# A change to a kernel

A Trainium2 kernel in raw Bass. Each change is traced through the code before it is run; then its result is given, and at the end why.

## The inputs

From the reference program:

~~~python
kernel_name = 'mk_early_fusion_d1_tok_img256_r4_0afba8'
~~~

The reference program's inputs, by name, type and shape:

~~~text
x: float32 [16, 1, 224, 224]
txt: float32 [16, 32, 64]
L0_tok_pe_w: float32 [64, 1, 4, 4]
L0_tok_pe_b: float32 [64]
L0_tok_pe_ng: float32 [64]
L0_tok_pe_nb: float32 [64]
L0_tok_n1g: float32 [2, 64]
L0_tok_n1b: float32 [2, 64]
L0_tok_qkv_w: float32 [2, 192, 64]
L0_tok_qkv_b: float32 [2, 192]
L0_tok_rpb: float32 [2, 169, 8]
L0_tok_proj_w: float32 [2, 64, 64]
L0_tok_proj_b: float32 [2, 64]
L0_tok_n2g: float32 [2, 64]
L0_tok_n2b: float32 [2, 64]
L0_tok_w1: float32 [2, 256, 64]
L0_tok_b1: float32 [2, 256]
L0_tok_w2: float32 [2, 64, 256]
L0_tok_b2: float32 [2, 64]
L0_attn_ln_g: float32 [64]
L0_attn_ln_b: float32 [64]
L0_attn_fwd_w_ih: float32 [192, 64]
L0_attn_fwd_w_hh: float32 [192, 64]
L0_attn_fwd_b_ih: float32 [192]
L0_attn_fwd_b_hh: float32 [192]
L0_attn_rev_w_ih: float32 [192, 64]
L0_attn_rev_w_hh: float32 [192, 64]
L0_attn_rev_b_ih: float32 [192]
L0_attn_rev_b_hh: float32 [192]
L0_attn_gate_w: float32 [64, 128]
L0_attn_gate_b: float32 [64]
L0_attn_out_w: float32 [64, 64]
L0_attn_out_b: float32 [64]
L0_ffn_router_w: float32 [8, 64]
L0_ffn_w1: float32 [8, 64, 64]
L0_ffn_b1: float32 [8, 64]
L0_ffn_w2: float32 [8, 64, 64]
L0_ffn_b2: float32 [8, 64]
~~~

## The kernel

This version passes the check below. Parts that the changes do not touch are left out, as marked.

~~~python
import concourse.bass as bass
from concourse import mybir
from contextlib import ExitStack
F32 = mybir.dt.float32
F16 = mybir.dt.float16
ACT = mybir.ActivationFunctionType
ALU = mybir.AluOpType
AX = mybir.AxisListType
NIMG, HB, C = 16, 8, 64
WS, GRID = 7, 56
SHIFT = WS // 2
NTOK = GRID * GRID
NTXT = 32
S = NTOK + NTXT
NW = GRID // WS
SC = WS * GRID
WT = WS * WS
NH, HD = 8, 8
KP = 64
EPS = 1e-5
LN_EXP = "natural_log_exp_and_others"
# ... lines 22 to 27 left out
def swin(nc, patches, wts, pew, vec, rpb, amask, hmask, consts, tok1, tok2):
    with ExitStack() as ctx:
        def sb(name, shape, dt=F32):
            return ctx.enter_context(nc.sbuf_tensor(name, shape, dt))
        def bank(name):
            return ctx.enter_context(nc.psum_tensor(name, [128, 512], F32))
# ... lines 34 to 39 left out
        ident = sb("ident", [128, 128])
        center = sb("center", [128, 128])
        mean = sb("mean", [128, 128])
        eps = sb("eps", [128, 1])
        rpb_l = sb("rpb_l", [128, 2, NH * WT])
        am = sb("am", [128, 4, NH * WT])
        bias = sb("bias", [128, 2, NH * WT])
        hm = sb("hm", [128, NH])
# ... lines 48 to 50 left out
        sq = [sb(f"sq{u}", [128, SC]) for u in (0, 1)]
        lnv = [sb(f"lnv{u}", [128, SC]) for u in (0, 1)]
        rs = [sb(f"rs{u}", [128, SC]) for u in (0, 1)]
        xn = [sb(f"xn{u}", [128, 512]) for u in (0, 1)]
# ... lines 55 to 59 left out
        R, RP = 4, 6
# ... lines 61 to 71 left out
        T = [bank(f"T{u}") for u in (0, 1)]
# ... lines 73 to 77 left out
        loaded = [sem(f"loaded{u}") for u in (0, 1)]
# ... lines 79 to 84 left out
        centered = {k: sem(f"centered_{k}") for k in "p12"}
        squared = {k: sem(f"squared_{k}") for k in "p12"}
        var_ready = {k: sem(f"var_ready_{k}") for k in "p12"}
        log_ready = {k: sem(f"log_ready_{k}") for k in "p12"}
        rstd_ready = {k: sem(f"rstd_ready_{k}") for k in "p12"}
        normed = {k: sem(f"normed_{k}") for k in "12"}
# ... lines 91 to 93 left out
        scores, biased, max_ready, shifted = sem("scores"), sem("biased"), sem("max_ready"), sem("shifted")
        exps, sum_ready, rcp_ready, probs = sem("exps"), sem("sum_ready"), sem("rcp_ready"), sem("probs")
# ... lines 96 to 98 left out
        up_done, gelu_done, down_done = sem("up_done"), sem("gelu_done"), sem("down_done")
# ... lines 100 to 102 left out
        def steps(eng, body, between=None):
# ... lines 104 to 127 left out
        def _(sp):
# ... lines 129 to 133 left out
            def ends(layer, s, q, u, wraps):
                head = (WS - SHIFT) * GRID
                base = (q * 2 + u) * NTOK
# ... lines 137 to 139 left out
            def body(layer, s, q, wraps):
                n = layer * NS + s * 4 + q
                for u in (0, 1):
                    sp.wait_ge(x_free, n * 2 + u + 1)
                    src, dst = (patches, px[u]) if layer == 0 else (tok1, x[u])
                    for at, c0, c1 in ends(0, s, q, u, False) if layer == 0 else ends(1, s, q, u, wraps):
                        sp.dma_start(dst[:, c0:c1], src[:, bass.ds(at, c1 - c0)]).then_inc(loaded[u], 16)
                for u in (0, 1):
                    sp.wait_ge(x_free, n * 2 + u + 3)
                    out = tok1 if layer == 0 else tok2
                    for at, c0, c1 in ends(layer, s, q, u, wraps):
                        sp.dma_start(out[:, bass.ds(at, c1 - c0)], xo[u][:, c0:c1]).then_inc(stored[u], 16)
# ... lines 152 to 159 left out
        def _(pe):
            mm = nc.tensor.matmul
# ... lines 162 to 181 left out
            def body(layer, s, q, wraps):
                n = layer * NS + s * 4 + q
                m = n * 2
                W = lambda blk: w[:, layer, blk, :]
# ... lines 186 to 250 left out
        def _(act):
            A = nc.scalar.activation
# ... lines 253 to 262 left out
            def body(layer, s, q, wraps):
# ... lines 264 to 313 left out
        def _(pool):
            TT = nc.gpsimd.tensor_tensor
            def body(layer, s, q, wraps):
                n = layer * NS + s * 4 + q
                m = n * 2
                for i in range(16 + PROB_LAG):
                    if i < 16:
                        pool.wait_ge(max_ready, m * 8 + i + 1)
                        TT(s2[i % R][:], s1[i % R][:], mx[i % R][:].unsqueeze(2).broadcast_to([128, NH, WT]),
                           ALU.subtract).then_inc(shifted, 1)
                    if i >= PROB_LAG:
                        j = i - PROB_LAG
                        if j >= RP:
                            pool.wait_ge(transposed, m * 8 + j - RP + 1)
                        pool.wait_ge(rcp_ready, m * 8 + j + 1)
                        TT(pn[j % RP][:, :, 0:WT], ex[j % R][:], rc[j % R][:].unsqueeze(2).broadcast_to([128, NH, WT]),
                           ALU.mult).then_inc(probs, 1)
# ... lines 331 to 333 left out
        def _(dve):
# ... lines 335 to 341 left out
            for l in (0, 1):
                V.tensor_tensor(vf[:, l, 0:3], G[l][:, 0:3], v[:, l * LV + QB:l * LV + VB + 1], ALU.add)
                last = V.tensor_tensor(vf[:, l, 4:8], G[l][:, 4:8], v[:, l * LV + B1:l * LV + B1 + 4], ALU.add)
# ... lines 345 to 358 left out
            def body(layer, s, q, wraps):
# ... lines 360 to 371 left out
                for u in (0, 1):
                    dve.wait_ge(rstd_ready["1"], m + u + 1)
                    for (a, w0, nw, c0, c1), (b, *_) in zip(windowed(G[u][:, 0:SC], layer), windowed(rs[u][:], layer)):
                        last = V.tensor_tensor(window_cols(xn[u], w0, nw, c0, c1), a, b, ALU.mult)
                    last.then_inc(normed["1"], 1)
                def blockdiag(i):
# ... lines 378 to 380 left out
                    V.scalar_tensor_tensor(kbd[i % 2][:], G[u][:, a * WT:(a + 1) * WT].unsqueeze(1).broadcast_to([128, NH, WT]),
                                           vf[:, layer, 1:2], hm[:].unsqueeze(2).broadcast_to([128, NH, WT]),
                                           ALU.add, ALU.mult).then_inc(kbd_ready, 1)
                blockdiag(0)
                for i in range(16 + SUM_LAG):
                    if i < 15:
                        blockdiag(i + 1)
                    if i < 16:
                        dve.wait_ge(scores, m * 8 + i + 1)
                        V.tensor_tensor(s1[i % R][:].rearrange("p h k -> p (h k)"), P[i % 2][:, 0:NH * WT],
                                        bias[:, 1 if i % 8 == NW - 1 else 0, :], ALU.add).then_inc(biased, 1)
                        dve.wait_ge(biased, m * 8 + i + 1)
                        V.tensor_reduce(mx[i % R][:], s1[i % R][:], AX.X, ALU.max).then_inc(max_ready, 1)
                    if i >= SUM_LAG:
                        j = i - SUM_LAG
                        dve.wait_ge(exps, m * 8 + j + 1)
                        V.tensor_reduce(sm[j % R][:], ex[j % R][:], AX.X, ALU.add).then_inc(sum_ready, 1)
                        dve.wait_ge(sum_ready, m * 8 + j + 1)
                        V.reciprocal(rc[j % R][:], sm[j % R][:]).then_inc(rcp_ready, 1)
                for u in (0, 1):
                    dve.wait_ge(proj_biased, m + u + 1)
                    for a, w0, nw, c0, c1 in windowed(x[u][:], layer):
                        last = V.tensor_tensor(a, window_cols(lnv[u], w0, nw, c0, c1), a, ALU.add)
                    last.then_inc(res_added, 1)
                for u in (0, 1):
                    dve.wait_ge(rstd_ready["2"], m + u + 1)
                    V.tensor_tensor(xn[u][:, 0:SC], G[u][:, 0:SC], rs[u][:], ALU.mult).then_inc(normed["2"], 1)
                for u in (0, 1):
                    dve.wait_ge(down_done, m + u + 1)
                    dve.wait_ge(stored[u], n * 32 + 1)
                    V.scalar_tensor_tensor(xo[u][:], O[u][:, 0:SC], col(layer * LV + B2), x[u][:],
                                           ALU.add, ALU.add).then_inc(x_free, 1)
            def between(k):
                dve.wait_ge(x_free, 2 * (NS if k == 0 else NS + 4 * (NW - 1)) + 2)
                for c in (0, 1):
                    last = V.tensor_tensor(bias[:, c, :], rpb_l[:, 1, :], am[:, 2 * k + c, :], ALU.add)
# ... lines 417 to 424 left out
def prepare(nc, consts, tok, txt, xparts, resid):
    Q = 4
    with ExitStack() as ctx:
# ... lines 428 to 431 left out
        center, mean = sb("center", [128, 128]), sb("mean", [128, 128])
        eps = sb("eps", [128, 2])
        each = lambda name, dt=F32: [sb(f"{name}{u}", [128, ROW], dt) for u in range(Q)]
        x, sq, l1, l2, r1, r2, xs, res = (each(k) for k in ("x", "sq", "l1", "l2", "r1", "r2", "xs", "res"))
# ... lines 436 to 439 left out
        loaded = [sem(f"loaded{u}") for u in range(Q)]
        stored = [sem(f"stored{u}") for u in range(Q)]
        centered, squared, var_ready, logs, rstd, hi, full, norm1, done = (
            sem(k) for k in ("centered", "squared", "var_ready", "logs", "rstd", "hi", "full", "norm1", "done"))
# ... lines 444 to 453 left out
        def _(sp):
            sp.dma_start(center[:], consts[1]).then_inc(consts_loaded, 16)
            sp.dma_start(mean[:], consts[2]).then_inc(consts_loaded, 16)
            rows = tok.rearrange("p (b t) -> p b t", b=HB)
            def load(tile, u, nt):
                src = rows[:, :, bass.ds(tile * GRID, nt)] if nt == GRID else txt.rearrange("p (b t) -> p b t", b=HB)
                sp.dma_start(x[u][:, 0:HB * nt].rearrange("p (b t) -> p b t", b=HB), src).then_inc(loaded[u], 16)
            def store(tile, u, nt):
                sp.wait_ge(done, tile + 1)
                at = bass.ds(tile * ROW, HB * nt)
                for dst, t in ((xparts[0], xa[u]), (xparts[1], xb[u]), (resid, res[u])):
                    sp.dma_start(dst[:, at], t[:, 0:HB * nt]).then_inc(stored[u], 16)
# ... lines 466 to 476 left out
            for u in range(Q):
                sp.wait_ge(stored[u], 48 * (GRID // Q + (u == 0)) + 1)
        @block.tensor
        def _(pe):
            pe.wait_ge(consts_loaded, 32)
            def body(n, us, nt):
                m, w = n * Q, HB * nt
                for u in us:
                    pe.wait_ge(loaded[u], 16 * n + 16)
                    nc.tensor.matmul(G[u][:, 0:w], center[:], x[u][:, 0:w], start=True, stop=True).then_inc(centered, 1)
                for u in us:
                    pe.wait_ge(squared, m + u + 1)
                    nc.tensor.matmul(O[u][:, 0:w], mean[:], sq[u][:, 0:w], start=True, stop=True).then_inc(var_ready, 1)
            tiles(pe, body)
        @block.scalar
        def _(act):
            A = nc.scalar.activation
            act.wait_ge(ready, 1)
            act.preload_act_table_set(LN_EXP)
            def body(n, us, nt):
                m, w = n * Q, HB * nt
                for u in us:
                    act.wait_ge(centered, m + u + 1)
                    A(sq[u][:, 0:w], G[u][:, 0:w], ACT.Square).then_inc(squared, 1)
                for u in us:
                    act.wait_ge(var_ready, m + u + 1)
                    A(l1[u][:, 0:w], O[u][:, 0:w], ACT.Ln, bias=eps[:, 0:1])
                    A(l2[u][:, 0:w], O[u][:, 0:w], ACT.Ln, bias=eps[:, 1:2], scale=1.0 + EPS).then_inc(logs, 1)
                    act.wait_ge(logs, m + u + 1)
                    A(r1[u][:, 0:w], l1[u][:, 0:w], ACT.Exp, scale=-0.5)
                    A(r2[u][:, 0:w], l2[u][:, 0:w], ACT.Exp, scale=-0.5).then_inc(rstd, 1)
            tiles(act, body)
        @block.vector
        def _(dve):
# ... lines 511 to 515 left out
            V.memset(res[0][:], 0.0).then_inc(ready, 1)
            dve.wait_ge(ready, 1)
            def body(n, us, nt):
                m = n * Q
                for u in us:
                    dve.wait_ge(rstd, m + u + 1)
                    dve.wait_ge(stored[u], n * 48 + 1)
                    c = by_image(G[u], nt)
                    V.scalar_tensor_tensor(by_token(xa[u], nt), c, HSCALE, by_image(r2[u], nt), ALU.mult, ALU.mult).then_inc(hi, 1)
                    V.scalar_tensor_tensor(by_token(xs[u], nt), c, HSCALE, by_image(r2[u], nt), ALU.mult, ALU.mult).then_inc(full, 1)
                    V.tensor_tensor(by_token(l1[u], nt), c, by_image(r1[u], nt), ALU.mult).then_inc(norm1, 1)
                    dve.wait_ge(full, m + u + 1)
                    V.tensor_tensor(xb[u][:, 0:HB * nt], xs[u][:, 0:HB * nt], xa[u][:, 0:HB * nt], ALU.subtract)
                    dve.wait_ge(norm1, m + u + 1)
                    V.tensor_tensor(by_token(res[u], nt), by_token(l1[u], nt), by_image(x[u], nt), ALU.add).then_inc(done, 1)
            tiles(dve, body)
def gru(nc, consts, wih, whh, gvec, xparts, hist):
    B, T = NIMG, T16
    with ExitStack() as ctx:
# ... lines 535 to 541 left out
        ident = sb("ident", [128, 128])
        ident_s = sb("ident_s", [128, 128], F16)
        bias = sb("bias", [128, 4])
# ... lines 545 to 576 left out
        def _(sp):
            for dst, src in ((wi[:].rearrange("p a b c -> p (a b c)"), wih), (flat(wh[:]), whh), (vecs[:], gvec),
                             (ident[:], consts[0])):
                sp.dma_start(dst, src).then_inc(weights_loaded, 16)
            def load(k, u):
                for p in (0, 1):
                    sp.dma_start(flat(x[:, u, 0, p]), xparts[p][:, bass.ds(k * (T * HB), T * HB)]).then_inc(x_loaded[u], 16)
                    sp.dma_start(flat(x[:, u, 1, p]), xparts[p][:, bass.ds((NBLK - 1 - k) * (T * HB), T * HB)])\
                        .then_inc(x_loaded[u], 16)
            load(0, 0)
            load(1, 1)
            def body(i, first, last):
                for u in (0, 1):
                    k = i * 2 + u
                    sp.wait_ge(h_ready, (k + 1) * T)
                    sp.dma_start(hist[:, bass.ds(k * (T * B), T * B)], flat(h[:, u])).then_inc(h_stored, 16)
                    if not last:
                        load(k + 2, u)
            blocks(sp, body)
            sp.wait_ge(h_stored, 16 * NBLK)
        PROJ = [(g, d, half, w, p) for g in range(3) for d in (0, 1) for half in (0, 1)
                for w, p in ((wi1, 0), (wi2, 0), (wi1, 1))]
        @block.tensor
        def _(pe):
            def mm(dst, a, b, start=False):
                return nc.tensor.matmul(dst, a, b, start=start, stop=True, skip_group_check=True)
# ... lines 603 to 613 left out
            def project(u, i):
                g, d, half, w, p = PROJ[i]
# ... lines 616 to 632 left out
            mm(NX[0][:, 0, :, 0], wh1[:, 2, :], zero[:]).then_inc(nh_ready, 1)
            def body(i, first, last):
                for u in (0, 1):
                    k = i * 2 + u
                    more = not (last and u == 1)
                    for j in range(T):
                        s = k * T + j
                        if more and j == 0:
                            pe.wait_ge(x_loaded[1 - u], (i + 1 + u) * 64)
                            set_biases(1 - u)
                        if more and j > 0:
                            for q in range(3 * (j - 1), min(3 * j, len(PROJ))):
                                project(1 - u, q)
                        if more or j < T - 1:
                            to = (u, j + 1) if j < T - 1 else (1 - u, 0)
                            pe.wait_ge(zh1_ready, s + 1)
                            state(zh1, *to, low=False)
                            pe.wait_ge(zh2_ready, s + 1)
                            state(zh2, *to, low=True)
                            pe.wait_ge(zn1_ready, s + 1)
                            state(zn1, *to, low=False)
                            pe.wait_ge(zn2_ready, s + 1)
                            state(zn2, *to, low=True, last=True)
            blocks(pe, body)
        @block.scalar
        def _(act):
            unscale = 1.0 / (HSCALE * WSCALE)
            def body(i, first, last):
                for u in (0, 1):
                    for j in range(T):
                        s = (i * 2 + u) * T + j
                        act.wait_ge(gates_ready, s + 1)
                        nc.scalar.activation(rz[:, :, :, 1], RZ[u][:, :, j, :], ACT.Sigmoid, scale=unscale).then_inc(rz_ready, 1)
                        act.wait_ge(rz_ready, s + 1)
                        nc.scalar.activation(omz[:], rz[:, 1, :, 1], ACT.Identity, scale=-HSCALE, bias=one_s[:])
                        act.wait_ge(pre_n_ready, s + 1)
                        nc.scalar.activation(n_[:], pre_n[:, :, 1], ACT.Tanh, scale=unscale).then_inc(n_ready, 1)
            blocks(act, body)
        @block.vector
        def _(dve):
# ... lines 673 to 690 left out
            for half in (0, 1):
                r = slice(C * half, C * half + C)
                chain(V.tensor_copy(wi1[r, half], wi_f[r]))
                chain(V.tensor_tensor(wi2[r, half], wi_f[r], wi1[r, half], ALU.subtract))
            chain(V.tensor_copy(wh1[:], wh[:]))
            chain(V.tensor_tensor(wh2[:], wh[:], wh1[:], ALU.subtract))
            for q in (0, 1):
                chain(V.tensor_scalar(bias_f[:, q, :], bias_f[:, q, :], bias[:, q:q + 1], None, ALU.add))
            side = flat(bias_f[:, 2:4]).rearrange("p (c e) -> p c e", e=2)
            for e, q in ((0, 3), (1, 2)):
                chain(V.tensor_scalar(side[:, :, e], side[:, :, e], bias[:, q:q + 1], None, ALU.add))
            chain(V.tensor_copy(bias1[:], bias_f[:]))
            V.tensor_tensor(bias2[:], bias_f[:], bias1[:], ALU.subtract).then_inc(ready, 1)
            def body(i, first, last):
                for u in (0, 1):
                    k = i * 2 + u
                    for j in range(T):
# ... lines 708 to 711 left out
                        V.tensor_tensor_scan(pre_n[:].rearrange("p b e -> p (b e)"), rz[:, 0].rearrange("p b e -> p (b e)"),
                                             NX[u][:, j].rearrange("p b e -> p (b e)"), 0.0, ALU.mult, ALU.add)\
                            .then_inc(pre_n_ready, 1)
                        if not (first and s == 0):
                            dve.wait_ge(h_ready, s)
                        V.tensor_tensor(zh1[:], rz[:, 1, :, 1], before, ALU.mult).then_inc(zh1_ready, 1)
                        V.tensor_tensor(zh[:], rz[:, 1, :, 1], before, ALU.mult).then_inc(zh_ready, 1)
                        dve.wait_ge(zh_ready, s + 1)
                        V.tensor_tensor(zh2[:], zh[:], zh1[:], ALU.subtract).then_inc(zh2_ready, 1)
                        dve.wait_ge(n_ready, s + 1)
                        V.tensor_tensor(zn1[:], n_[:], omz[:], ALU.mult).then_inc(zn1_ready, 1)
                        V.tensor_tensor(zn[:], n_[:], omz[:], ALU.mult).then_inc(zn_ready, 1)
                        dve.wait_ge(zn_ready, s + 1)
                        V.tensor_tensor(zn2[:], zn[:], zn1[:], ALU.subtract).then_inc(zn2_ready, 1)
                        if j == 0 and not first:
                            dve.wait_ge(h_stored, 16 * (k - 1))
                        V.tensor_tensor(h[:, u, j], zn[:], zh[:], ALU.add).then_inc(h_ready, 1)
            blocks(dve, body)
NE = 8
TT = 48
TC = TT * HB
CH = TC // 128
MSTEP = S // TT // 2
MV_OB, MV_GB, MV_B1 = 0, 1, 2
def mixture(nc, consts, gru_w, out_w, router, wexp, b2w, sel_c, mvec, low_c, rank_c, hist, resid, out):
    with ExitStack() as ctx:
        def sb(name, shape, dt=F32):
            return ctx.enter_context(nc.sbuf_tensor("m_" + name, shape, dt))
        def sem(name):
            return ctx.enter_context(nc.semaphore("m_" + name))
        def bank(name):
            return ctx.enter_context(nc.psum_tensor("m_" + name, [128, 512], F32))
        two = lambda name, shape: [sb(f"{name}{u}", shape) for u in (0, 1)]
        ident, center, mean = sb("ident", [128, 128]), sb("center", [128, 128]), sb("mean", [128, 128])
        gw = sb("gw", [128, 3, C])
        ow, rw, we = sb("ow", [128, 128]), sb("rw", [128, 2 * NE]), sb("we", [128, NE, 2, 128])
        bw, sel = sb("bw", [2 * NE, 128]), sb("sel", [2 * NE, NE, 128])
        mv, low, rank_at = sb("mv", [128, 10]), sb("low", [128, NE, NE]), sb("rank_at", [128, NE])
# ... lines 750 to 765 stand in the diff
                 "based routed logits_kept max_ready less_max beat_ready beat_upper ranks_a rank_ready lexp_ready chosen_ready "
# ... lines 767 to 772 stand in the diff
            for dst, src in ((ident[:], consts[0]), (center[:], consts[1]), (mean[:], consts[2]), (flat(gw[:]), gru_w),
                             (ow[:], out_w), (rw[:], router), (we[:].rearrange("p a b c -> p (a b c)"), wexp), (bw[:], b2w),
                             (flat(sel[:]), sel_c), (mv[:], mvec), (flat(low[:]), low_c), (rank_at[:], rank_c)):
                sp.dma_start(dst, src).then_inc(weights_loaded, 16)
            def load(t, u):
                sp.dma_start(flat(fr[u][0:C]), hist[0:C, bass.ds(t * (TT * NIMG), TT * NIMG)]).then_inc(loaded[u], 16)
# ... lines 779 to 890 stand in the diff
            dve.wait_ge(weights_loaded, 12 * 16)
            V.memset(eps[:], EPS).then_inc(stored[0], 1)
            V.memset(lmx[0][:], 0.0).then_inc(stored[1], 1)
            V.tensor_scalar(gw[:, 0, :], gw[:, 0, :], 1.0 / HSCALE, None, ALU.mult)
            V.tensor_scalar(gw[:, 1, :], gw[:, 1, :], 0.5 / HSCALE, None, ALU.mult)
            V.tensor_scalar(gw[:, 2, :], gw[:, 2, :], 1.0 / HSCALE, None, ALU.mult)
            V.tensor_scalar(mv[:, MV_GB:MV_GB + 1], mv[:, MV_GB:MV_GB + 1], 0.5, None, ALU.mult).then_inc(on["done"], 1)
            V.memset(hg[0][:, 0:1], 0.0).then_inc(on["done"], 1)
            dve.wait_ge(on["done"], 2)
# ... lines 900 to 957 stand in the diff
    import numpy as np
    return np.concatenate([a, a], 0)
def _diag(a):
    import numpy as np
    z = np.zeros((2, a.shape[0], 2, a.shape[1]), a.dtype)
    z[0, :, 0], z[1, :, 1] = a, a
    return z.reshape(2 * a.shape[0], 2 * a.shape[1])
def swin_inputs(i):
    import numpy as np
    f = np.float32
    x = _halves(i["x"].reshape(NIMG, GRID, 4, GRID, 4))
    patches = x.transpose(0, 3, 5, 1, 2, 4).reshape(32, HB * NTOK)
    blocks, vecs = [], []
    for l in range(2):
        qkv = i["L0_tok_qkv_w"][l]
        blocks += [_diag(qkv[k * C:(k + 1) * C].T) for k in range(3)] + [_diag(i["L0_tok_proj_w"][l].T)]
        blocks += [_diag(i["L0_tok_w1"][l][c * C:(c + 1) * C].T) for c in range(4)]
        blocks += [_diag(i["L0_tok_w2"][l][:, c * C:(c + 1) * C].T) for c in range(4)]
        vecs += [i["L0_tok_" + k][l] for k in ("n1g", "n1b", "n2g", "n2b")]
        vecs += [i["L0_tok_qkv_b"][l][k * C:(k + 1) * C] for k in range(3)] + [i["L0_tok_proj_b"][l], i["L0_tok_b2"][l]]
        vecs += [i["L0_tok_b1"][l][c * C:(c + 1) * C] for c in range(4)]
    vecs += [i["L0_tok_pe_b"], i["L0_tok_pe_ng"], i["L0_tok_pe_nb"]]
    at = np.arange(WT)
    rel = (at[:, None] // WS - at[None] // WS + WS - 1) * (2 * WS - 1) + at[:, None] % WS - at[None] % WS + WS - 1
    part = lambda at: np.where(at < WS - SHIFT, 0, 1)
    row, col = part(at // WS), part(at % WS)
    differ = [np.zeros((WT, WT), bool), col[:, None] != col[None], row[:, None] != row[None]]
    differ.append(differ[1] | differ[2])
    def rows(t):
        z = np.zeros((2, KP, NH * WT), f)
        z[:, :WT] = t.reshape(WT, -1)
        return z.reshape(128, -1)
    rpb = np.concatenate([rows(i["L0_tok_rpb"][l][rel].transpose(0, 2, 1)) for l in range(2)], 1)
    amask = np.concatenate([rows(np.repeat(np.where(d, f(-100), f(0))[:, None], NH, 1)) for d in differ], 1)
    heads = _dup((np.arange(C)[:, None] // HD == np.arange(NH)[None]).astype(f))
    mean = _diag(np.full((C, C), 1.0 / C, f))
    consts = np.stack([np.eye(128, dtype=f), np.eye(128, dtype=f) - mean, mean])
    return {"patches": patches, "wts": np.concatenate(blocks, 1), "pew": _diag(i["L0_tok_pe_w"].reshape(C, 16).T),
            "vec": _dup(np.stack(vecs, 1)), "rpb": rpb, "amask": amask, "hmask": heads, "consts": consts}
def gru_inputs(i):
    import numpy as np
    f = np.float32
    d2 = ("fwd", "rev")
    wih = np.stack([i[f"L0_attn_{d}_w_ih"].reshape(3, C, C) for d in d2])
    wih = _dup(wih.transpose(3, 0, 1, 2).reshape(C, -1))
    whh = np.zeros((2, C, 3, 2, C), f)
    for n, d in enumerate(d2):
        whh[n, :, :, n] = i[f"L0_attn_{d}_w_hh"].reshape(3, C, C).transpose(2, 0, 1)
    bias = [np.concatenate([i[f"L0_attn_{d}_{b}"][g * C:(g + 1) * C] for d in d2]) for b in ("b_ih", "b_hh") for g in range(3)]
    gvec = np.stack([_dup(i["L0_attn_ln_g"])] + bias + [_dup(i["L0_attn_ln_b"])], 1)
    txt = _halves(i["txt"]).transpose(0, 3, 1, 2).reshape(128, HB * NTXT)
    return {"wih": wih, "whh": whh.reshape(128, -1), "gvec": gvec, "txt": txt}
def mixture_inputs(i):
    import numpy as np
    f = np.float32
    eye, zero = np.eye(C, dtype=f), np.zeros((C, C), f)
    ow = i["L0_attn_out_w"].T
    gru_w = np.concatenate([i["L0_attn_gate_w"].T, np.concatenate([eye, -eye]), np.concatenate([zero, ow])], 1)
    wexp = np.concatenate([_diag(i[k][e]) for e in range(NE) for k in ("L0_ffn_w1", "L0_ffn_w2")], 1)
    sel = np.zeros((2, NE, NE, 2, C), f)
# ... lines 1018 to 1022 left out
    after = (e[None] > e[:, None]).astype(f)
    low = np.repeat(after.reshape(1, -1), 128, 0)
    rank = np.repeat((2 - e).astype(f)[None], 128, 0)
# ... lines 1026 to 1050 left out
~~~

## The check

Each version is built for the chip and then run in the instruction-level simulator with its race detector on. The run must end, and the outputs must be finite and agree with the reference within bounds. A version can fail by a data race, a semaphore race, a deadlock, NaN or inf, wrong values, a read of memory that it has not written, or a refusal by the build. The simulator fills memory that was never written with NaN and refuses most reads of bytes that still belong to an earlier tile. The race detector takes semaphore waits and drains, with what follows from them, as order. Queue order serves between TensorE's matmuls and transposes, except in the row-tile case below; on another engine it does not order a compute instruction's write after an earlier compute instruction's read, whatever the distance. It also counts as data races, when nothing orders them, two engines on one PSUM bank and 32-partition quadrant, reads included; two matmuls from different row tiles of one tiling mode into one bank and quadrant; and two Pool instructions in which different Q7 cores both read or both write the same 16 partitions, the cores being counted from each operand's start partition. A wait on an engine's compute instruction covers its earlier compute instructions. Most reads of SBUF or PSUM bytes last written under another tensor's name are refused, padding included.

## Change 1, to the kernel above

~~~diff
--- before.py
+++ after.py
@@ -750,16 +750,18 @@
         eps = sb("eps", [128, 1])
         fr, rev = two("fr", [128, TT, NIMG]), two("rev", [128, TT, NIMG])
         res, th, p = two("res", [128, TC]), two("th", [128, TC]), two("p", [128, TC])
-        h2, sq, lnv, rs, xn, base = (two(k, [128, TC]) for k in ("h2", "sq", "lnv", "rs", "xn", "base"))
+        h2, sq, lnv, rs = (two(k, [128, TC]) for k in ("h2", "sq", "lnv", "rs"))
+        xn, base = ([two(f"{k}{i}", [128, TC]) for i in (0, 1)] for k in ("xn", "base"))
         G6 = CH * 2
         lg, lx, lexp, rank, chosen, comb = (two(k, [128, G6, NE]) for k in ("lg", "lx", "lexp", "rank", "chosen", "comb"))
         beat = two("beat", [128, G6, NE, NE])
         rk2 = two("rk2", [128, G6, NE])
         lmx, lsum, lrc = (two(k, [128, G6]) for k in ("lmx", "lsum", "lrc"))
-        ct = two("ct", [2 * NE, TC])
+        ct = [two(f"ct{i}", [2 * NE, TC]) for i in (0, 1)]
         hg, hm = two("hg", [128, TC]), two("hm", [128, TC])
         y = two("y", [128, TC])
-        A_, B_, U, W = ([bank(f"{k}{u}") for u in (0, 1)] for k in "ABUW")
+        A_, B_, L, W = (bank(k) for k in "ABLW")
+        U, Y = ([bank(f"{k}{u}") for u in (0, 1)] for k in "UY")
         weights_loaded, scaled, ready = sem("weights_loaded"), sem("scaled"), sem("ready")
         loaded, stored = [sem("loaded0"), sem("loaded1")], [sem("stored0"), sem("stored1")]
         names = ("aligned gate_done tanh_done gated mixed summed centered squared var_ready log_ready rstd_ready normed "
@@ -767,6 +769,15 @@
                  "kept_exp sum_ready rcp_ready comb_ready comb_t comb_kept up_done spread gelu_done weighted down_done done").split()
         on = {k: sem(k) for k in names}
         block = ctx.enter_context(nc.Block())
+        SLOTS, LATER = 2 * NE + 2, 6
+        def pairs(eng, body, front):
+            for i in range(SLOTS):
+                front(0, 0, i)
+            with eng.Fori(0, (MSTEP - 1) // 2) as k:
+                for par in (0, 1):
+                    n = 2 * k + par
+                    body(n, par, lambda i: front(n + 1, 1 - par, i))
+            body(MSTEP - 1, 0, lambda i: None)
         @block.sync
         def _(sp):
             flat = lambda t: t.rearrange("p a b -> p (a b)")
@@ -779,112 +790,134 @@
                 sp.dma_start(flat(rev[u][C:128]), hist[C:128, bass.ds((2 * MSTEP - 1 - t) * (TT * NIMG), TT * NIMG)])\
                     .then_inc(loaded[u], 16)
                 sp.dma_start(res[u][:], resid[:, bass.ds(t * TC, TC)]).then_inc(loaded[u], 16)
-            def body(n, last):
-                for u in (0, 1):
-                    t = n * 2 + u
-                    sp.wait_ge(on["summed"], t + 1)
-                    if not last:
-                        load(t + 2, u)
+            def reload(n):
+                for u in (0, 1):
+                    sp.wait_ge(on["summed"], n * 2 + u + 1)
+                    load(n * 2 + 2 + u, u)
+            def store(n):
                 for u in (0, 1):
                     t = n * 2 + u
                     sp.wait_ge(on["done"], t + 3)
                     sp.dma_start(out[:, bass.ds(t * TC, TC)], y[u][:]).then_inc(stored[u], 16)
             load(0, 0)
             load(1, 1)
-            with sp.Fori(0, MSTEP - 1) as n:
-                body(n, False)
-            body(MSTEP - 1, True)
+            reload(0)
+            with sp.Fori(0, MSTEP - 2) as n:
+                reload(n + 1)
+                store(n)
+            store(MSTEP - 2)
+            store(MSTEP - 1)
             for u in (0, 1):
                 sp.wait_ge(stored[u], 16 * MSTEP + 1)
         @block.gpsimd
         def _(pool):
-            with pool.Fori(0, MSTEP) as n:
-                m = n * 2
-                for u in (0, 1):
-                    pool.wait_ge(on["normed"], m + u + 1)
-                    nc.gpsimd.tensor_tensor(base[u][:], h2[u][:], xn[u][:], ALU.add).then_inc(on["based"], 1)
+            def front(n, par, i):
+                for u in (0, 1):
+                    if i - LATER * u == 5:
+                        pool.wait_ge(on["normed"], n * 2 + u + 1)
+                        nc.gpsimd.tensor_tensor(base[par][u][:], h2[u][:], xn[par][u][:], ALU.add).then_inc(on["based"], 1)
+            def body(n, par, ahead):
+                for i in range(SLOTS):
+                    ahead(i)
+            pairs(pool, body, front)
         @block.tensor
         def _(pe):
             def mm(dst, a, b, start=True, stop=True, **k):
                 return nc.tensor.matmul(dst, a, b, start=start, stop=stop, **k)
             pe.wait_ge(ready, 1)
-            with pe.Fori(0, MSTEP) as n:
+            def front(n, par, i):
+                for u in (0, 1):
+                    t, k = n * 2 + u, i - LATER * u
+                    if k == 0:
+                        pe.wait_ge(loaded[u], n * 48 + 48)
+                        pe.wait_ge(on["aligned"], t + 1)
+                        if not (isinstance(t, int) and t == 0):
+                            pe.wait_ge(on["normed"], t)
+                        for w, bk in ((0, A_), (1, B_)):
+                            for half in (0, 1):
+                                last = mm(bk[C * half:C * half + C, 0:TC], gw[:, w, :], fr[u][:, :, HB * half:HB * half + HB])
+                        last.then_inc(on["gate_done"], 1)
+                    if k == 1:
+                        pe.wait_ge(on["gated"], t + 1)
+                        for half in (0, 1):
+                            mm(A_[C * half:C * half + C, 0:TC], gw[:, 2, :], fr[u][:, :, HB * half:HB * half + HB])
+                        mm(A_[:, 0:TC], ow[:], p[u][:], start=False, skip_group_check=True).then_inc(on["mixed"], 1)
+                    if k == 2:
+                        pe.wait_ge(on["summed"], t + 1)
+                        mm(B_[:, 0:TC], center[:], h2[u][:]).then_inc(on["centered"], 1)
+                    if k == 3:
+                        pe.wait_ge(on["squared"], t + 1)
+                        mm(A_[:, 0:TC], mean[:], sq[u][:]).then_inc(on["var_ready"], 1)
+                    if k == 5:
+                        pe.wait_ge(on["normed"], t + 1)
+                        if not (isinstance(t, int) and t == 0):
+                            pe.wait_ge(on["comb_kept"], t)
+                        for c in range(CH):
+                            last = mm(L[:, 2 * NE * c:2 * NE * (c + 1)], xn[par][u][:, 128 * c:128 * (c + 1)], rw[:])
+                        last.then_inc(on["routed"], 1)
+                    if k == 10:
+                        pe.wait_ge(on["comb_ready"], t + 1)
+                        for c in range(CH):
+                            last = nc.tensor.transpose(L[0:2 * NE, 128 * c:128 * (c + 1)],
+                                                       comb[u][:, 2 * c:2 * c + 2, :].rearrange("p a b -> p (a b)"), ident[:])
+                        last.then_inc(on["comb_t"], 1)
+            def body(n, par, ahead):
                 m = n * 2
-                pe.wait_ge(on["done"], m + 2)
-                for u in (0, 1):
-                    pe.wait_ge(loaded[u], n * 48 + 48)
-                    pe.wait_ge(on["aligned"], m + u + 1)
-                    for i, bk in ((0, A_[u]), (1, B_[u])):
-                        for half in (0, 1):
-                            last = mm(bk[C * half:C * half + C, 0:TC], gw[:, i, :], fr[u][:, :, HB * half:HB * half + HB])
-                    last.then_inc(on["gate_done"], 1)
-                for u in (0, 1):
-                    for half in (0, 1):
-                        mm(U[u][C * half:C * half + C, 0:TC], gw[:, 2, :], fr[u][:, :, HB * half:HB * half + HB])
-                    pe.wait_ge(on["gated"], m + u + 1)
-                    mm(U[u][:, 0:TC], ow[:], p[u][:], start=False, skip_group_check=True).then_inc(on["mixed"], 1)
-                for u in (0, 1):
-                    pe.wait_ge(on["summed"], m + u + 1)
-                    mm(A_[u][:, 0:TC], center[:], h2[u][:]).then_inc(on["centered"], 1)
-                for u in (0, 1):
-                    pe.wait_ge(on["squared"], m + u + 1)
-                    mm(B_[u][:, 0:TC], mean[:], sq[u][:]).then_inc(on["var_ready"], 1)
-                for u in (0, 1):
-                    pe.wait_ge(on["normed"], m + u + 1)
-                    for c in range(CH):
-                        last = mm(A_[u][:, 2 * NE * c:2 * NE * (c + 1)], xn[u][:, 128 * c:128 * (c + 1)], rw[:])
-                    last.then_inc(on["routed"], 1)
-                for u in (0, 1):
-                    pe.wait_ge(on["comb_ready"], m + u + 1)
-                    for c in range(CH):
-                        last = nc.tensor.transpose(A_[u][0:2 * NE, 128 * c:128 * (c + 1)],
-                                                   comb[u][:, 2 * c:2 * c + 2, :].rearrange("p a b -> p (a b)"), ident[:])
-                    last.then_inc(on["comb_t"], 1)
-                for i in range(2 * NE + 2):
+                for i in range(SLOTS):
                     if i >= 2:
                         e, u = (i - 2) // 2, i % 2
                         pe.wait_ge(on["weighted"], m * NE + i - 2 + 1)
-                        last = mm(B_[u][:, 0:TC], we[:, e, 1, :], hm[u][:], start=False, stop=e == NE - 1)
+                        last = mm(Y[u][:, 0:TC], we[:, e, 1, :], hm[u][:], start=False, stop=e == NE - 1)
                         if e == NE - 1:
                             last.then_inc(on["down_done"], 1)
                     if i < 2 * NE:
                         e, u = i // 2, i % 2
+                        mm(U[u][:, 0:TC], we[:, e, 0, :], xn[par][u][:]).then_inc(on["up_done"], 1)
                         if e == 0:
                             pe.wait_ge(on["comb_kept"], m + u + 1)
-                            mm(B_[u][:, 0:TC], bw[:], ct[u][:], stop=False)
-                        mm(U[u][:, 0:TC], we[:, e, 0, :], xn[u][:]).then_inc(on["up_done"], 1)
-                        mm(W[u][:, 0:TC], sel[:, e, :], ct[u][:]).then_inc(on["spread"], 1)
+                            pe.wait_ge(on["done"], m + u + 1)
+                            mm(Y[u][:, 0:TC], bw[:], ct[par][u][:], stop=False)
+                        if i >= 1:
+                            pe.wait_ge(on["weighted"], m * NE + i)
+                        mm(W[:, 0:TC], sel[:, e, :], ct[par][u][:]).then_inc(on["spread"], 1)
+                    ahead(i)
+            pairs(pe, body, front)
         @block.scalar
         def _(act):
             A = nc.scalar.activation
             act.wait_ge(ready, 1)
-            with act.Fori(0, MSTEP) as n:
-                m = n * 2
-                for u in (0, 1):
-                    act.wait_ge(loaded[u], n * 48 + 48)
-                    A(fr[u][C:128], rev[u][C:128, ::-1, :], ACT.Copy).then_inc(on["aligned"], 1)
-                for u in (0, 1):
-                    act.wait_ge(on["gate_done"], m + u + 1)
-                    A(th[u][:], A_[u][:, 0:TC], ACT.Tanh, scale=0.5, bias=mv[:, MV_GB:MV_GB + 1]).then_inc(on["tanh_done"], 1)
-                act.preload_act_table_set(LN_EXP)
-                for u in (0, 1):
-                    act.wait_ge(on["centered"], m + u + 1)
-                    A(sq[u][:], A_[u][:, 0:TC], ACT.Square).then_inc(on["squared"], 1)
-                for u in (0, 1):
-                    act.wait_ge(on["var_ready"], m + u + 1)
-                    A(lnv[u][:], B_[u][:, 0:TC], ACT.Ln, bias=eps[:]).then_inc(on["log_ready"], 1)
-                    act.wait_ge(on["log_ready"], m + u + 1)
-                    A(rs[u][:], lnv[u][:], ACT.Exp, scale=-0.5).then_inc(on["rstd_ready"], 1)
-                for u in (0, 1):
-                    act.wait_ge(on["less_max"], m + u + 1)
-                    A(lexp[u][:], lx[u][:], ACT.Exp).then_inc(on["lexp_ready"], 1)
-                for u in (0, 1):
-                    act.wait_ge(on["comb_t"], m + u + 1)
-                    A(ct[u][:], A_[u][0:2 * NE, 0:TC], ACT.Copy).then_inc(on["comb_kept"], 1)
-                for i in range(2 * NE):
-                    e, u = i // 2, i % 2
-                    act.wait_ge(on["up_done"], m * NE + i + 1)
-                    A(hg[u][:], U[u][:, 0:TC], ACT.Gelu, bias=mv[:, MV_B1 + e:MV_B1 + e + 1]).then_inc(on["gelu_done"], 1)
+            def front(n, par, i):
+                for u in (0, 1):
+                    t, k = n * 2 + u, i - LATER * u
+                    if k == 0:
+                        act.wait_ge(loaded[u], n * 48 + 48)
+                        A(fr[u][C:128], rev[u][C:128, ::-1, :], ACT.Copy).then_inc(on["aligned"], 1)
+                    if k == 1:
+                        act.wait_ge(on["gate_done"], t + 1)
+                        A(th[u][:], A_[:, 0:TC], ACT.Tanh, scale=0.5, bias=mv[:, MV_GB:MV_GB + 1]).then_inc(on["tanh_done"], 1)
+                    if k == 3:
+                        act.wait_ge(on["centered"], t + 1)
+                        A(sq[u][:], B_[:, 0:TC], ACT.Square).then_inc(on["squared"], 1)
+                    if k == 4:
+                        act.preload_act_table_set(LN_EXP)
+                        act.wait_ge(on["var_ready"], t + 1)
+                        A(lnv[u][:], A_[:, 0:TC], ACT.Ln, bias=eps[:]).then_inc(on["log_ready"], 1)
+                        act.wait_ge(on["log_ready"], t + 1)
+                        A(rs[u][:], lnv[u][:], ACT.Exp, scale=-0.5).then_inc(on["rstd_ready"], 1)
+                    if k == 7:
+                        act.wait_ge(on["less_max"], t + 1)
+                        A(lexp[u][:], lx[u][:], ACT.Exp).then_inc(on["lexp_ready"], 1)
+                    if k == 11:
+                        act.wait_ge(on["comb_t"], t + 1)
+                        A(ct[par][u][:], L[0:2 * NE, 0:TC], ACT.Copy).then_inc(on["comb_kept"], 1)
+            def body(n, par, ahead):
+                for i in range(SLOTS):
+                    ahead(i)
+                    if i < 2 * NE:
+                        e, u = i // 2, i % 2
+                        act.wait_ge(on["up_done"], n * (2 * NE) + i + 1)
+                        A(hg[u][:], U[u][:, 0:TC], ACT.Gelu, bias=mv[:, MV_B1 + e:MV_B1 + e + 1]).then_inc(on["gelu_done"], 1)
+            pairs(act, body, front)
         @block.vector
         def _(dve):
             V = nc.vector
@@ -900,58 +933,68 @@
             V.memset(hg[1][:, 0:1], 0.0).then_inc(ready, 1)
             dve.wait_ge(ready, 1)
             bc = lambda t: t.unsqueeze(2).broadcast_to([128, G6, NE])
-            with dve.Fori(0, MSTEP) as n:
-                m = n * 2
-                for u in (0, 1):
-                    dve.wait_ge(on["tanh_done"], m + u + 1)
-                    V.scalar_tensor_tensor(p[u][:], th[u][:], 1.0, B_[u][:, 0:TC], ALU.add, ALU.mult).then_inc(on["gated"], 1)
-                for u in (0, 1):
-                    dve.wait_ge(on["mixed"], m + u + 1)
-                    V.scalar_tensor_tensor(h2[u][:], U[u][:, 0:TC], mv[:, MV_OB:MV_OB + 1], res[u][:], ALU.add, ALU.add)\
-                        .then_inc(on["summed"], 1)
-                for u in (0, 1):
-                    dve.wait_ge(on["rstd_ready"], m + u + 1)
-                    V.tensor_tensor(xn[u][:], A_[u][:, 0:TC], rs[u][:], ALU.mult).then_inc(on["normed"], 1)
-                for u in (0, 1):
-                    dve.wait_ge(on["routed"], m + u + 1)
-                    V.tensor_copy(lg[u][:].rearrange("p a b -> p (a b)"), A_[u][:, 0:G6 * NE]).then_inc(on["logits_kept"], 1)
-                    dve.wait_ge(on["logits_kept"], m + u + 1)
-                    V.tensor_reduce(lmx[u][:], lg[u][:], AX.X, ALU.max).then_inc(on["max_ready"], 1)
-                    V.tensor_tensor(beat[u][:], lg[u][:].unsqueeze(2).broadcast_to([128, G6, NE, NE]),
-                                    lg[u][:].unsqueeze(3).broadcast_to([128, G6, NE, NE]), ALU.is_gt).then_inc(on["beat_ready"], 1)
-                    dve.wait_ge(on["max_ready"], m + u + 1)
-                    V.tensor_tensor(lx[u][:], lg[u][:], bc(lmx[u][:]), ALU.subtract).then_inc(on["less_max"], 1)
-                    dve.wait_ge(on["beat_ready"], m + u + 1)
-                    V.tensor_tensor(beat[u][:], beat[u][:], low[:].unsqueeze(1).broadcast_to([128, G6, NE, NE]), ALU.mult)\
-                        .then_inc(on["beat_upper"], 1)
-                    dve.wait_ge(on["beat_upper"], m + u + 1)
-                    V.tensor_reduce(rank[u][:], beat[u][:], AX.X, ALU.add)
-                    V.tensor_reduce(rk2[u][:], beat[u][:].rearrange("p g e j -> p g j e"), AX.X, ALU.add).then_inc(on["ranks_a"], 1)
-                    dve.wait_ge(on["ranks_a"], m + u + 1)
-                    V.tensor_tensor(rank[u][:], rank[u][:], rk2[u][:], ALU.subtract).then_inc(on["rank_ready"], 1)
-                    dve.wait_ge(on["rank_ready"], m + u + 1)
-                    V.tensor_tensor(chosen[u][:], rank[u][:], rank_at[:].unsqueeze(1).broadcast_to([128, G6, NE]), ALU.is_lt)\
-                        .then_inc(on["chosen_ready"], 1)
-                for u in (0, 1):
-                    dve.wait_ge(on["lexp_ready"], m + u + 1)
-                    dve.wait_ge(on["chosen_ready"], m + u + 1)
-                    V.tensor_tensor(lexp[u][:], lexp[u][:], chosen[u][:], ALU.mult).then_inc(on["kept_exp"], 1)
-                    dve.wait_ge(on["kept_exp"], m + u + 1)
-                    V.tensor_reduce(lsum[u][:], lexp[u][:], AX.X, ALU.add).then_inc(on["sum_ready"], 1)
-                    dve.wait_ge(on["sum_ready"], m + u + 1)
-                    V.reciprocal(lrc[u][:], lsum[u][:]).then_inc(on["rcp_ready"], 1)
-                    dve.wait_ge(on["rcp_ready"], m + u + 1)
-                    V.tensor_tensor(comb[u][:], lexp[u][:], bc(lrc[u][:]), ALU.mult).then_inc(on["comb_ready"], 1)
-                for i in range(2 * NE):
-                    u = i % 2
-                    dve.wait_ge(on["spread"], m * NE + i + 1)
-                    dve.wait_ge(on["gelu_done"], m * NE + i + 1)
-                    V.tensor_tensor(hm[u][:], hg[u][:], W[u][:, 0:TC], ALU.mult).then_inc(on["weighted"], 1)
-                for u in (0, 1):
-                    dve.wait_ge(on["down_done"], m + u + 1)
-                    dve.wait_ge(on["based"], m + u + 1)
+            def front(n, par, i):
+                for u in (0, 1):
+                    t, k = n * 2 + u, i - LATER * u
+                    if k == 1:
+                        dve.wait_ge(on["tanh_done"], t + 1)
+                        V.scalar_tensor_tensor(p[u][:], th[u][:], 1.0, B_[:, 0:TC], ALU.add, ALU.mult).then_inc(on["gated"], 1)
+                    if k == 2:
+                        dve.wait_ge(on["mixed"], t + 1)
+                        if not (isinstance(t, int) and t < 2):
+                            dve.wait_ge(on["based"], t - 1)
+                        V.scalar_tensor_tensor(h2[u][:], A_[:, 0:TC], mv[:, MV_OB:MV_OB + 1], res[u][:], ALU.add, ALU.add)\
+                            .then_inc(on["summed"], 1)
+                    if k == 4:
+                        dve.wait_ge(on["rstd_ready"], t + 1)
+                        V.tensor_tensor(xn[par][u][:], B_[:, 0:TC], rs[u][:], ALU.mult).then_inc(on["normed"], 1)
+                    if k == 6:
+                        dve.wait_ge(on["routed"], t + 1)
+                        V.tensor_copy(lg[u][:].rearrange("p a b -> p (a b)"), L[:, 0:G6 * NE]).then_inc(on["logits_kept"], 1)
+                        dve.wait_ge(on["logits_kept"], t + 1)
+                        V.tensor_reduce(lmx[u][:], lg[u][:], AX.X, ALU.max).then_inc(on["max_ready"], 1)
+                        dve.wait_ge(on["max_ready"], t + 1)
+                        V.tensor_tensor(lx[u][:], lg[u][:], bc(lmx[u][:]), ALU.subtract).then_inc(on["less_max"], 1)
+                    if k == 7:
+                        V.tensor_tensor(beat[u][:], lg[u][:].unsqueeze(2).broadcast_to([128, G6, NE, NE]),
+                                        lg[u][:].unsqueeze(3).broadcast_to([128, G6, NE, NE]), ALU.is_gt).then_inc(on["beat_ready"], 1)
+                        dve.wait_ge(on["beat_ready"], t + 1)
+                        V.tensor_tensor(beat[u][:], beat[u][:], low[:].unsqueeze(1).broadcast_to([128, G6, NE, NE]), ALU.mult)\
+                            .then_inc(on["beat_upper"], 1)
+                    if k == 8:
+                        dve.wait_ge(on["beat_upper"], t + 1)
+                        V.tensor_reduce(rank[u][:], beat[u][:], AX.X, ALU.add)
+                        V.tensor_reduce(rk2[u][:], beat[u][:].rearrange("p g e j -> p g j e"), AX.X, ALU.add).then_inc(on["ranks_a"], 1)
+                        dve.wait_ge(on["ranks_a"], t + 1)
+                        V.tensor_tensor(rank[u][:], rank[u][:], rk2[u][:], ALU.subtract).then_inc(on["rank_ready"], 1)
+                        dve.wait_ge(on["rank_ready"], t + 1)
+                        V.tensor_tensor(chosen[u][:], rank[u][:], rank_at[:].unsqueeze(1).broadcast_to([128, G6, NE]), ALU.is_lt)\
+                            .then_inc(on["chosen_ready"], 1)
+                    if k == 9:
+                        dve.wait_ge(on["lexp_ready"], t + 1)
+                        dve.wait_ge(on["chosen_ready"], t + 1)
+                        V.tensor_tensor(lexp[u][:], lexp[u][:], chosen[u][:], ALU.mult).then_inc(on["kept_exp"], 1)
+                        dve.wait_ge(on["kept_exp"], t + 1)
+                        V.tensor_reduce(lsum[u][:], lexp[u][:], AX.X, ALU.add).then_inc(on["sum_ready"], 1)
+                        dve.wait_ge(on["sum_ready"], t + 1)
+                        V.reciprocal(lrc[u][:], lsum[u][:]).then_inc(on["rcp_ready"], 1)
+                        dve.wait_ge(on["rcp_ready"], t + 1)
+                        V.tensor_tensor(comb[u][:], lexp[u][:], bc(lrc[u][:]), ALU.mult).then_inc(on["comb_ready"], 1)
+            def body(n, par, ahead):
+                for i in range(SLOTS):
+                    ahead(i)
+                    if i < 2 * NE:
+                        u = i % 2
+                        dve.wait_ge(on["spread"], n * (2 * NE) + i + 1)
+                        dve.wait_ge(on["gelu_done"], n * (2 * NE) + i + 1)
+                        V.tensor_tensor(hm[u][:], hg[u][:], W[:, 0:TC], ALU.mult).then_inc(on["weighted"], 1)
+                for u in (0, 1):
+                    t = n * 2 + u
+                    dve.wait_ge(on["down_done"], t + 1)
+                    dve.wait_ge(on["based"], t + 1)
                     dve.wait_ge(stored[u], n * 16 + 1)
-                    V.tensor_tensor(y[u][:], B_[u][:, 0:TC], base[u][:], ALU.add).then_inc(on["done"], 1)
+                    V.tensor_tensor(y[u][:], Y[u][:, 0:TC], base[par][u][:], ALU.add).then_inc(on["done"], 1)
+            pairs(dve, body, front)
 def _halves(a):
     return a.reshape((2, HB) + a.shape[1:])
 def _dup(a):
~~~

### Trace

1. Hunks in order.
- Buffers: `xn`, `base`, `ct` gain a parity index. Banks become single `A_, B_, L, W` plus `U[2], Y[2]`.
- `pairs`: prologue `front(0,0,i)`, a `Fori` of two bodies, then a last body. SLOTS=18, LATER=6.
- SP: `reload` and `store` are split and `reload` runs one step ahead.
- Pool, PE, ACT, DVE: front stage k=i-6u is interleaved into the expert slots. New waits are `normed t`, `comb_kept t`, `done m+u+1`, `weighted m*NE+i` and `based t-1`. `pe.wait_ge(done, m+2)` is removed.

2. Counts. S=3168, MSTEP=3168//48//2=33, TC=384, CH=3, G6=6. The loop makes 16 trips, with n=0..31 and fronts 1..32. The last body has n=32, par 0, matching front(32, 1-1=0). PSUM holds 4+2+2=8 banks. SBUF grows by five or six tiles of 1536 B, which is small. For u=1, k reaches 11 at i=17, so every stage is issued.

3. SP. Loads are t=0,1, then reload(0..31) up to t=65. Stores cover n=0..32. `reload(n+1)` waits on `summed` 2n+3 and 2n+4, produced in body n at slots 2 and 8, which need no store of n. `store(n)` waits on `done` t+3. DVE's `stored[u] ≥ 16n+1` needs store(n-1), which follows reload(n) and comes earlier. The next load on `loaded[u]` waits on `summed`, which follows both `loaded` waits, so the count is unambiguous. `summed` also covers the reads of `fr` (via `mixed`), `rev` (via `aligned`) and `res`.

4. Deadlock? Within a slot PE issues body then front, while ACT and DVE issue front then body.
- PE k0 needs ACT k0 of the same slot, which ACT issues ahead of gelu i.
- PE k1 waits on `gated`, from DVE k1, from ACT k1, from PE k0.
- DVE `hm` i follows DVE front i and waits on `spread` i, which PE issues before its own front i. DVE front k1, k2, k6 need only PE slot i-1 or ACT in the same slot.
- DVE k4 needs ACT k4, then PE k3. DVE k9 needs ACT k7. ACT k11 needs PE k10.
- PE u=1 k5 at i=11 waits on `comb_kept` t from ACT u=0 k11 at i=11, which needs only PE i=10.
- PE `done m+u+1`: with the initial 2, y of tile t gives t+3, so tile m+u-2 gives m+u+1. DVE issues it at the end of the previous body.
- PE slot 0 k0 needs `loaded`, from reload, from `summed`, all earlier.

No cycle forms.

5. Bank `A_`. The sequence is PE k0 write, ACT tanh (`gate_done`), PE k1 (`gated` follows `tanh_done`), DVE h2 (`mixed`), PE k3 (`squared` ← `centered` ← `summed`), ACT Ln (`var_ready`), next PE k0 (`normed t` ← `rstd_ready`, after Ln). In k1 the two halves use start=True on different quadrants, and the `ow` matmul then accumulates onto set bits, by the zero-region rule of the Trainium skill, "PSUM — Partial Sum Buffer".

6. Bank `B_`. The sequence is PE k0, DVE p (`tanh_done`), PE k2 (`summed`, later on DVE than p), ACT Square, DVE xn (`rstd_ready`, after Square), next PE k0 via `normed t`. Every pair is ordered.

7. Bank `L`. PE k5 waits on `comb_kept t`, the previous tile's ACT copy. DVE copies after `routed`. The transpose waits on `comb_ready`, later than that copy, and ACT copies after `comb_t`. Tile u=1 writes at i=11, after u=0's copy. The next u=0 waits for the copy made at i=17.

8. `W`, `U`, `Y`, `hm`, `hg`.
- `W` at i≥1 waits on `weighted m*NE+i`, the `hm` of slot i-1. At i=0 the earlier reader is slot 15 of the previous body, waited at i=17 (`weighted` m*NE+16).
- `U[u]` at i≥2 follows the `weighted` wait of i-2, which follows gelu i-2. At i=0,1 the waits at slots 16,17 of the previous body cover it.
- `Y[u]` start waits on `done`, and the y read waits on `down_done`.
- `hm[u]` rewrite waits on `spread` i, later on PE than the down matmul of i-2.
- `hg[u]` rewrite waits on `up_done` i, which follows `weighted` i-2.

9. Parity buffers.
- `xn[par]` is written by front(n+1) at k = 4. Body n-1's up matmuls are covered by DVE's `spread` waits, and Pool's read by `based` at y.
- `ct[par]` is written at k = 11 after `comb_t`, a PE instruction later than body n-1's reads.
- `base[par][u]` of tile T is written after `normed` T+1. The earlier reader is DVE's y of body n-1. That `normed` comes from a later DVE instruction, and a wait covers earlier ones.
- For T=2,3 the parity-1 tile is fresh, and every new name is written before its first read.

10. `h2[u]` rewrite. `based t-1` means Pool's read of tile t-2 is done, and PE's read is covered by `mixed`. In the loop at par=0, t=2 waits on `based` 1, which the prologue produced.

11. `fr[u][C:128]` by ACT waits only on `loaded`, whose DMA waited on `summed` of tile t-2, after PE's reads. `th[u]` rewrite waits on `gate_done` ← `normed t` on DVE, later than p of t-2. `p[u]` rewrite follows `tanh_done` ← PE k0, later than the `ow` matmul. `sq`, `lnv` and `rs` go through PE chains the same way: `rs` follows `var_ready` ← `summed`, after xn of t-2.

12. DVE same-engine pairs.
- At k7 `beat` reads `lg`, waited by `logits_kept` at k6.
- `lg[u]` is rewritten after `routed` ← `normed` t+1, a later DVE instruction, which covers the old reads.
- `beat`, `rank`, `chosen`, `lexp`, `lx` and `comb` are rewritten after the same chain. ACT's `lexp` write waits on `less_max`. PE's read of `comb` precedes `routed`.
- `y[u]` follows `stored`.

13. Activation tables. Preload now stands at k4, and Tanh, Square, Copy and Exp at k7 interleave with Gelu. The Trainium skill, "ScalarE: Activation LUTs", states that the compiler places a load before every activation that needs one. How `preload_act_table_set` interacts with that pass is not in the printed lines. The k10 transposes and the `0:TC` matmuls write different banks, and the transposes and the k5 matmuls, which both write `L`, share one row tile.

14. Weighing. No unordered pair, cycle or unwritten read was found. The riskiest new access is the single bank `W`, closed by `pe.wait_ge(on["weighted"], m * NE + i)` and, at i=0, by the slot-17 wait. `L` follows, closed by `comb_kept`. The residual risk lies in the builder's handling of the register expressions and the table loads. The version is expected to pass.

Verdict before the run: it passes the check (chance of passing: 80 in 100).

### Result

The version passed the check.

## Why change 1 passed

A near version failed with a data race:

~~~text
RaceCondition: Single-core race (core 0)
WRITE(m_h20) without proper synchronization with prior op READ(m_h20) which is Pool instruction #2085, but this WRITE is only synchronized with Pool instructions through #2084.
Prior Instruction I-8308 :  PL TensorTensor wait:S[m_normed]>=1 out=[dt.float32@m_base00_set:[[384, 128], [1, 384]]] in=[dt.float32@m_h20_set:[[384, 128], [1, 384]], dt.float32@m_xn00_set:[[384, 128], [1, 384]]] op=AluOpType.add  update:S[m_based]++1
[cut]
~~~

From that version to this one:

~~~diff
--- before.py
+++ after.py
@@ -900,6 +900,6 @@
                         A(sq[u][:], B_[:, 0:TC], ACT.Square).then_inc(on["squared"], 1)
                     if k == 4:
+                        act.preload_act_table_set(LN_EXP)
                         act.wait_ge(on["var_ready"], t + 1)
-                        act.preload_act_table_set(LN_EXP)
                         A(lnv[u][:], A_[:, 0:TC], ACT.Ln, bias=eps[:]).then_inc(on["log_ready"], 1)
                         act.wait_ge(on["log_ready"], t + 1)
@@ -942,4 +942,6 @@
                     if k == 2:
                         dve.wait_ge(on["mixed"], t + 1)
+                        if not (isinstance(t, int) and t < 2):
+                            dve.wait_ge(on["based"], t - 1)
                         V.scalar_tensor_tensor(h2[u][:], A_[:, 0:TC], mv[:, MV_OB:MV_OB + 1], res[u][:], ALU.add, ALU.add)\
                             .then_inc(on["summed"], 1)
~~~

The change runs the front stages of step n+1 inside the expert slots of step n, so each buffer of the front stages without a parity index is rewritten one step earlier. `h2[u]` is such a buffer. Pool reads it in the `base[par][u]` add, and DVE rewrites it at k == 2 for tile t+2.

In the kernel before the change, `dve.wait_ge(on["based"], m + u + 1)` ahead of the `y` add came before the next `h2` write on DVE. After the change that wait stands at the end of `body`, behind the slot-2 and slot-8 writes. The chain through `mixed` and `normed` does not pass through Pool.

The added line `dve.wait_ge(on["based"], t - 1)` closes the gap: tile t-2 raises `based` to t-1. The near version lacks it. Its message names the prior access, Pool's read of `m_h20` into `m_base00` under `normed>=1`, which is tile 0. The message names the write as `m_h20`, and in the printed code only DVE's k == 2 instruction writes `h2`. Its first write of `h2[0]` after tile 0 is at t=2, where the added wait asks for `based` 1. The other differing hunk only moves `preload_act_table_set` ahead of the `var_ready` wait on ACT and does not touch `h2`.

The rule comes from the check: only semaphore waits and drains, with what follows from them, order a write after another engine's read. The Trainium skill, "Trainium Architecture — The Big Picture", calls unsynchronised access by two engines a real hazard. Behaviour on a chip: not run.

The trace in hindsight. The forecast was right. Step 10 decided it: `based t-1` orders the `h2[u]` write after Pool's read, with t=2 needing `based` 1, the pair the near version's message points to. Steps 5 to 8 closed the single banks.

Step 2 is loose in "five or six tiles of 1536 B": the growth is six tiles, two each for `xn`, `base` and `ct`. Step 4 is false in saying that DVE's k1, k2 and k6 need only PE or ACT: k2 also waits on Pool's `based` t-1. Pool raises that count in the previous front, so no cycle forms.

Step 14 named `W` the riskiest access, while the near version broke on `h2`. Step 13 rested on builder behaviour that is not printed. The pass settles, for the build and the simulator, the doubt on register expressions in the waits.

To carry over. When a change moves the front stages of the next step into the current step, list each buffer that keeps a single copy. For every reader on another engine, check that a wait on that reader's semaphore, or a chain of waits that covers the read, still comes before the new, earlier write.
